# A change to a kernel

A Trainium2 kernel in raw Bass. Each change is traced through the code before it is run; then its result is given, and at the end why.

## The inputs

The reference program's inputs, by name, type and shape:

~~~text
L0_attn_x: float32 [8, 512, 128]
L0_attn_wq: float32 [128, 128]
L0_attn_wk: float32 [128, 128]
L0_attn_wv: float32 [128, 128]
L0_attn_wo: float32 [128, 128]
L0_ffn_Wg: float32 [8, 128]
L0_ffn_W1: float32 [8, 352, 128]
L0_ffn_W2: float32 [8, 128, 352]
L0_ffn_W3: float32 [8, 352, 128]
L1_attn_Wq: float32 [128, 128]
L1_attn_Wk: float32 [128, 128]
L1_attn_Wv: float32 [128, 128]
L1_attn_lambda_params: float32 [4]
L1_attn_g1: float32 [128]
L1_attn_g2: float32 [8]
L1_attn_g3: float32 [128]
L1_attn_W1: float32 [128, 128]
L1_attn_W2: float32 [128, 128]
L1_ffn_router_w: float32 [160, 128]
L1_ffn_expert_bias: float32 [160]
L1_ffn_w_gate: float32 [160, 64, 128]
L1_ffn_w_down: float32 [160, 128, 64]
L1_ffn_w_gate_shared: float32 [64, 128]
L1_ffn_w_down_shared: float32 [128, 64]
~~~

## The kernel

This version passes the check below. Parts that the changes do not touch are left out, as marked.

~~~python
import concourse.bass as bass
from concourse import mybir
from contextlib import ExitStack
import numpy as np
F32 = mybir.dt.float32
BF16 = mybir.dt.bfloat16
I32, U32 = mybir.dt.int32, mybir.dt.uint32
ALU = mybir.AluOpType
ACT = mybir.ActivationFunctionType
AX = mybir.AxisListType
P = 128
D = 128
NB = 8
L = 512
T = L // P
H = 16
HD = D // H
E0, HID0 = 8, 352
E1, INTER = 160, 64
TOPK1 = 8
PART = 4
TERMS = 4
CH = 3
# ... lines 24 to 30 stand in the diff
Q = 4
SG = E1 // Q
MORE_PAGES = L * TOPK1 // P
FIRST_PAGES = E1 + MORE_PAGES
LAST_DYNAMIC = E1 + (NB - 1) * MORE_PAGES
LAST_STATIC = LAST_DYNAMIC + MORE_PAGES
NJ = LAST_STATIC + E1
NG = NJ // Q
# ... lines 39 to 43 left out
LAMBDA_INIT = 0.8 - 0.6 * float(np.exp(-0.3 * 0))
SCALE1 = 1.0 / float(np.sqrt(D // 2))
PER_BATCH = dict(
# ... lines 47 to 53 stand in the diff
    x_loaded=16, xr_loaded=16, x1_stored=16, xn1T_stored=16, scattered=8 * T * TOPK1, scattered_b=8 * T * TOPK1,
    dve_link=0, pool_link=T * TOPK1 // PART + 2,
# ... lines 56 to 65 left out
    def next(self, name, by=1):
        self.count[name] += by
        for names in self.readers.values():
            if name in names:
                names.remove(name)
        return self.sems[name][0], self.value(name, self.count[name])
# ... lines 72 to 84 left out
STREAM0 = ("xg0_loaded", "xt0_ps", "xt0_ready", "g_ps", "up_ps", "silu_ready", "h0_ready", "y0_ps", "y0_ready", "y0_st0", "y0_st1",
           "w0_in0", "w0_in1", "w0_in2", "ew_ready", "idx0_ready", "scat0", "shift0_ready", "took0", "comb_in", "comb_ready")
def page_at(k):
# ... lines 88 to 97 stand in the diff
                     (49 + 10 * t, "scores_a"), (50 + 10 * t, "mask_a"), (52 + 10 * t, "scores_b"), (53 + 10 * t, "mask_b"),
# ... lines 99 to 113 stand in the diff
        table.setdefault(54 + 10 * t, []).append(("weights_b", t))
    for at, names in ATTENTION.items():
# ... lines 116 to 125 stand in the diff
    "xg0", "xg1", "xg2", "xt_ps", "xt_ready", "gt_ps", "h_ready", "ht_ps", "ht_ready", "y_ps", "y_ready", "yst0", "yst1", "yst2",
    "xin_loaded", "qkv_ps", "elu_ready", "ex_ready", "mixed", "a_ready", "aT_ps", "aT_ready", "h1_ps", "gl_ready", "o1_ps", "s1_ready",
# ... lines 128 to 131 left out
GATHER0 = FIRST_PAGES // Q
GSTEP = MORE_PAGES // Q
# ... lines 134 to 136 left out
for b in range(NB - 1):
    ORDER += range(GATHER0 + GSTEP * b, GATHER0 + GSTEP * (b + 1))
    FOR_GATHER.append(len(ORDER))
    first = LAST_STATIC // Q + sum(BESIDE[:b])
# ... lines 141 to 145 left out
FIXED = [g < SG or g >= LAST_STATIC // Q for g in ORDER]
TURNED = [k - sum(FIXED[:k]) for k in range(NG + 1)]
DYNAMIC = [k for k in range(NG) if not FIXED[k]]
# ... lines 149 to 155 stand in the diff
    return (0, T, b + 1) if b < NB - 1 else (*ENDS[part], NB + part)
def plan(slot, *items):
# ... lines 158 to 180 left out
for b in range(1, NB):
# ... lines 182 to 184 left out
    w0, w1, w2, w3 = (4, 7, 10, 14) if b < NB - 1 else (4, 5, 6, 8)
# ... lines 186 to 193 left out
    plan(base + w1, ("weigh", b, 1))
    if more:
        plan(base + w1, ("mix", c, 2))
# ... lines 197 to 205 left out
        plan(base + w3, ("end", b, 0))
plan(PERIOD7 + 5, ("end", NB - 1, 0))
# ... lines 208 to 214 stand in the diff
    for s in table.get(u, []):
        name, t = s if isinstance(s, tuple) else (s, 0)
        if kind(name, t) in want:
            yield name, t
def build(nc, a, out):
    ctx, first = ExitStack(), ExitStack()
    with ctx:
        def sb(name, shape, dt=F32):
            return first.enter_context(nc.sbuf_tensor(name, shape, dt))
        def keep(name, shape, dt=F32):
            return ctx.enter_context(nc.sbuf_tensor(name, shape, dt))
        def dram(name, shape, dt=F32):
            return nc.dram_tensor(name, shape, dt, kind="Internal").ap()
        wff = keep("wff", [P, GZ // 2 + 3 * E0 * HPAD])
        wgz = wff[:, 0:GZ]
        w1_0, w3_0, w2_0 = (wff[:, GZ // 2 + i * E0 * HPAD:GZ // 2 + (i + 1) * E0 * HPAD] for i in range(3))
        w2_0 = w2_0.rearrange("p (u d) -> p u d", u=E0 * CH)
        wd_1 = keep("wd_1", [P, E1 // 2 * D])
        parts0, at0 = [], 0
        for n in (PAGES0 + 1) * D, RW0 * WCOLS, 2 * Q * P, 3 * HPAD, 2 * Q * D:
# ... lines 235 to 237 left out
        xg0 = parts0[0].rearrange("p (g q d) -> p g q d", q=Q, d=D)
        wdyn = parts0[1].rearrange("p (r c) -> p r c", r=RW0)
        xT0 = parts0[2].rearrange("p (a c) -> p a c", a=2)
        h0 = parts0[3].rearrange("p (r c) -> p r c", r=3)
        ys0 = parts0[4].rearrange("p (a q d) -> p a q d", a=2, q=Q)
        wgs, wds = keep("wgs", [P, INTER]), keep("wds", [INTER, D])
        wqkv1, wf1, wf2 = keep("wqkv1", [P, 3 * D]), keep("wf1", [P, D]), keep("wf2", [P, D])
        g1c, g2r, g3r, lam = keep("g1c", [P, 1]), keep("g2r", [P, HD]), keep("g3r", [P, D]), keep("lam", [P, 4])
        coef, lw = keep("coef", [P, HD]), keep("lw", [P, 4])
        g2w, g2q, g23 = keep("g2w", [P, D]), keep("g2q", [P, HD]), keep("g23", [P, D])
        ident, zero = keep("ident", [P, P]), keep("zero", [P, D])
        silu_table = keep("silu_table", [1, 1], BF16)
        neg_half, pause, ppause = keep("neg_half", [P, H]), keep("pause", [P, 1]), keep("ppause", [P, 1])
        r1all, nr1all = keep("r1all", [P, NB, T]), keep("nr1all", [P, NB, T])
        w8all, idxy = keep("w8all", [P, NB, T * TOPK1]), keep("idxy", [P, NB, T * 8], U32)
        idx, xn1 = keep("idx", [P, T * 8], U32), keep("xn1", [P, T, D])
        tabi = keep("tabi", [P, 2, JB])
        xs, xn0 = sb("xs", [P, T, D]), sb("xn0", [P, T, D])
        wqkv0, xn0Tn = sb("wqkv0", [P, 3 * D]), sb("xn0Tn", [P, L])
        wo0, wr0 = sb("wo0", [P, D]), sb("wr0", [P, E0])
        cosr, sinr = sb("cosr", [P, T, HD]), sb("sinr", [P, T, HD])
# ... lines 259 to 265 left out
        pl0, pl1, p80, cmp0, ejr0 = sb("pl0", [P, T, E0]), sb("pl1", [P, T, E0]), sb("p80", [P, T, 8]), sb("cmp0", [P, MORE0, E0]), sb("ejr0", [P, MORE0])
        eq0, w20n, w20 = sb("eq0", [P, T, 2, E0]), sb("w20n", [P, T, 2]), sb("w20", [P, T, 2])
# ... lines 268 to 274 stand in the diff
        kp, states = sb("kp", [P, 2, D]), sb("states", [P, T, D])
        qkT, qm = sb("qkT", [P, 2 * P]), sb("qm", [P, 4, P])
        dn, oT = sb("dn", [P, T * H]), sb("oT", [P, L])
        wr1, bias1 = sb("wr1", [P, E1]), sb("bias1", [P, E1])
        before, onesb = sb("before", [P, P], BF16), sb("onesb", [P, P], BF16)
# ... lines 280 to 283 left out
        att = sb("att", [P, 4, 4 * P])
        attf = att[:].rearrange("p g c -> p (g c)")
        xr, x1n, xn1Tn = sb("xr", [P, T, D]), sb("x1n", [P, T, D]), sb("xn1Tn", [P, L])
        ms1, r1, s8 = sb("ms1", [P, T]), sb("r1", [P, T]), sb("s8", [P, T])
        w8, terms = sb("w8", [P, T, TOPK1]), sb("terms", [P, TERMS, E1])
# ... lines 289 to 304 left out
        xg, xT = keep("xg", [P, RX, Q, D]), keep("xT", [P, 2, Q * P])
        h, hT = keep("h", [P, 2, Q * P]), keep("hT", [P, 2, Q * P])
        ys, y8 = keep("ys", [P, RY, Q, D]), keep("y8", [P, RG, TOPK1, D])
        tabs = keep("tabs", [1, 2, JB * P], I32)
        xin, xsh = keep("xin", [P, L]), keep("xsh", [P, L])
        neg, pos1, v1 = keep("neg", [P, T, 2 * D]), keep("pos1", [P, T, 2 * D]), keep("v1", [P, T, D])
        prod, kv, kvc = keep("prod", [P, 2, HD * D]), keep("kv", [P, 2, HD * HD]), keep("kvc", [P, 2, HD * HD])
        at1, sq, sqg = keep("at1", [P, T * H, HD]), keep("sq", [P, T * H, HD]), keep("sqg", [P, T * H, HD])
        sh2, inv = keep("sh2", [P, T * H]), keep("inv", [P, T * H])
        ms, hms, rt, rsd = (keep(n, [P, T * H + T]) for n in ("ms", "hms", "rt", "rsd"))
        bits = keep("bits", [P, T * H + T], I32)
        a1b, a1T = keep("a1b", [P, T, D]), keep("a1T", [P, L])
        gl = a1T
        s1b, sg = keep("s1b", [P, RS, T, D]), keep("sg", [INTER, L])
        x1f, og = keep("x1f", [P, T, D]), keep("og", [P, T, D])
        rows = dram("rows", (NJ * P, D))
        y_d = dram("y_rows", (NJ * P, D))
        rows0, y0_d = dram("rows0", ((PAGES0 + 1) * P, D)), dram("y0_rows", ((PAGES0 + 1) * P, D))
        x1_d = dram("x1_d", (NB, P, T, D))
        xn1T_d = dram("xn1T_d", (NB, P, L))
        gy = ctx.enter_context(nc.psum_tensor("GY", [P, 2, 512], F32))
        G = [gy[:, 0, :], gy[:, 1, :]]
        ps = {n: ctx.enter_context(nc.psum_tensor(n, [P, 512], F32)) for n in ("B", "V", "ACC", "U", "X0", "X1")}
        B, V = ps["B"], ps["V"]
        ACC, U, X0, X1 = ps["ACC"], ps["U"], ps["X0"], ps["X1"]
        XT, HP, HTP, A0, A1, A2 = U, B, ACC, X0, X1, V
        def summed(b, t):
# ... lines 332 to 338 stand in the diff
        two = {n: ctx.enter_context(nc.semaphore(n)) for n in STAGE2}
        early = [(ident, "ident"), (wr0, "wr0"), (c0, "c0"), (before, "before"), (onesb, "onesb")]
        small = [(wqkv0, "wqkv0"), (cosr, "cosr"), (sinr, "sinr"),
# ... lines 342 to 346 left out
        block = ctx.enter_context(nc.Block())
        def layer0(seen, fori, f0):
            f0(-2, {"pre1"})
            f0(-1, {"pre1", "pre2"})
            f0(0, {"att", "pre1", "pre2"})
# ... lines 352 to 361 stand in the diff
        def pages_of(b):
            if not isinstance(b, int) or 0 <= b < NB - 1:
                return range(PAGES0)
            return range(PAGES0 - AHEAD0, PAGES0) if b == -1 else range(PAGES0 - AHEAD0) if b == NB - 1 else range(0)
        def weights_in(b, j):
            return b * (16 * len(range(j % RW0, MORE0, RW0))) + 16 * (j // RW0 + 1)
        def turns_of(b):
            if not isinstance(b, int) or 0 <= b < NB - 1:
                return (0, 1, 2, 3)
            return (2, 3) if b == -1 else (0, 1) if b == NB - 1 else ()
        def page_count(b, k):
            return b * PAGES0 + (AHEAD0 + k + 1)
        UP = [(U, B)[k % 2] for k in range(PAGES0 - 1)] + [ACC]
        def settled(eng, seen, name, by=1):
            if seen.count[name]:
                eng.wait_ge(sem[name], seen.value(name, seen.count[name]))
            seen.next(name, by)
        @block.sync
        def _(sp):
# ... lines 381 to 384 left out
            for t, n in early:
                sp.dma_start(t[:], a[n]).then_inc(loaded["early"], 16)
            for t, n in ((w1_0, "w1_0"), (w3_0, "w3_0"), (w2_0, "w2_0")):
                sp.dma_start(t, a[n]).then_inc(loaded[n], 16)
            for t, n in small:
                sp.dma_start(t[:], a[n]).then_inc(loaded["small"], 16)
            load(xr[:], x_v[0], "xr_loaded")
            sp.wait_ge(once["zero_ready"], 1)
            def clear(pages_d, first, n, name):
                sp.dma_start(pages_d.rearrange("(j p) d -> p j d", p=P)[:, bass.ds(first, n), :], zero[:].unsqueeze(1).broadcast_to([P, n, D]))\
                    .then_inc(loaded[name], 16)
            clear(rows0, 0, PAGES0 + 1, "zeros0")
# ... lines 397 to 406 stand in the diff
            def store0(b, k, g):
                upto(sp, "y0_ready", page_count(b, k))
                n = TURN_PAGES[g]
                sp.dma_start(y0_v[g][:, 0:n, :], ys0[:, g % 2, 0:n, :]).then_inc(r0[f"y0_st{g % 2}"], 16)
            def weights0(table, js):
                _, es = nc.values_load_multi_w_load_instructions(
                    table[0:1, js[0]:js[-1] + 1], engines=[mybir.EngineType.SP], min_val=0, max_val=E0 - 1,
# ... lines 414 to 429 stand in the diff
                    if last:
                        clear(rows, LAST_DYNAMIC, NJ - LAST_DYNAMIC, "zeros7")
                    else:
# ... lines 433 to 451 stand in the diff
                if "pre1" in want:
                    sp.wait_ge(*seen.next("xn0_ready"))
# ... lines 454 to 466 stand in the diff
            f0(0, {"att", "pre1", "pre2"})
            f0(1, {"res", "att", "pre1", "pre2"})
            with sp.Fori(2, NB - 3) as g:
                seen.loop(g, 2)
                f0(g, {"res", "att", "pre1", "pre2"})
                seen.loop_end(NB - 5)
            f0(NB - 3, {"res", "att", "pre1", "pre2"}, more_x=False)
            f0(NB - 2, {"res", "att", "pre2"})
            f0(NB - 1, {"res", "att"})
            for h in range(2):
                upto(sp, f"y0_st{h}", 32 * NB)
            upto(sp, "y0_ps", PAGES0 * NB)
            sp.dma_start(wd_1[:], a["wd_1"]).then_inc(loaded["w1"], 16)
            rows_v = rows.rearrange("(g p q) d -> g p q d", q=Q, p=P)
            y_v = y_d.rearrange("(g p q) d -> g p q d", q=Q, p=P)
# ... lines 482 to 485 left out
            def load_rows(k):
                if k == FIRST_LAST:
                    for n in ("scattered", "scattered_b"):
                        sp.wait_ge(sem[n], 8 * T * TOPK1 * NB)
                    sp.wait_ge(loaded["zeros7"], 16)
# ... lines 491 to 505 left out
            def seam(s):
                if s == STORE_X1:
                    sp.wait_ge(sem["x1_ready"], NB)
                    load(x1_d[NB - 1], x1n[:], "x1_stored")
                if s == STORE_XN1:
                    sp.wait_ge(sem["xn1T_ready"], NB)
                    load(xn1T_d[NB - 1], xn1Tn[:], "xn1T_stored")
                if s == FIRST_INPUTS:
                    sp.wait_ge(sem["x1_stored"], 16 * NB)
                    sp.wait_ge(sem["xn1T_stored"], 16 * NB)
                    sp.wait_ge(once["first_done"], 1)
                    load_xin(0)
                    load_end(0)
# ... lines 519 to 525 stand in the diff
            load_rows(1)
            for s in range(LAST_SLOT):
                if s + 2 < NG:
# ... lines 529 to 546 left out
        def _(pe):
# ... lines 548 to 652 left out
            def s_xn1_T(t):
                pe.wait_ge(*seen.next("xn1_ready"))
# ... lines 655 to 657 left out
            def s_router1(t):
                pe.wait_ge(*seen.next("xn1T_ready"))
# ... lines 660 to 665 left out
                last.then_inc(sem["lg1_ps"], 1)
# ... lines 667 to 686 left out
            steps = {n[2:]: f for n, f in locals().items() if n.startswith("s_")}
            def others(table, u, want):
                for name, t in beside(table, u, want):
                    if name in steps:
                        steps[name](t)
            def turn0(b, j):
                g = TURN_OF[j]
                upto(pe, "xg0_loaded", b * 16 + (16 if j < 2 else 32))
                if j == 0:
                    upto(pe, "y0_ready", page_count(b, -1))
                upto(pe, "xt0_ready", b * 4 + (2 + j))
# ... lines 698 to 700 left out
            def first_two(b, k, which, bank):
                p = page_at(k)
                x = xT0[:, p // Q % 2, p % Q * P:(p % Q + 1) * P]
                for c in range(CH):
                    if p < E0:
                        w = (w1_0, w3_0)[which][:, p * HPAD + c * P:p * HPAD + (c + 1) * P]
                    else:
                        w = wdyn[:, (p - E0) % RW0, which * HPAD + c * P:which * HPAD + (c + 1) * P]
                    last = nc.tensor.matmul(bank[:, c * P:(c + 1) * P], w, x, start=True, stop=True)
# ... lines 710 to 716 stand in the diff
                first_two(b, k, 0, G[k % 2])
            def up0(b, k):
                if k == PAGES0 - 1:
                    upto(pe, "xt0_ready", b * 4 + 6)
                else:
                    upto(pe, "y0_ready", page_count(b, k - 2 if k > 1 else k - 3))
                first_two(b, k, 1, UP[k])
            def down0(b, k):
                p = page_at(k % PAGES0)
                upto(pe, "h0_ready", page_count(b, k))
                for c in range(CH):
                    w = w2_0[:, p * CH + c, :] if p < E0 else wdyn[:, (p - E0) % RW0, 2 * HPAD + c * P:2 * HPAD + (c + 1) * P]
                    last = nc.tensor.matmul(UP[k][:, HPAD:HPAD + D], h0[:, k % 3, c * P:(c + 1) * P], w, start=(c == 0), stop=(c == CH - 1))
                last.then_inc(r0["y0_ps"], 1)
            def f0(b, want):
                ks = pages_of(b)
                for s in range(SPAN0 * PAGES0):
                    k, part = divmod(s, SPAN0)
                    if isinstance(b, int) and b == 0 and s == SMALL_FROM:
                        pe.wait_ge(loaded["small"], 16 * len(small))
                    if isinstance(b, int) and b == -1:
                        for at, n in ((SPAN0 * ks[0], "w1_0"), (SPAN0 * ks[0] + 2, "w3_0"), (SPAN0 * (ks[0] + 1) + 4, "w2_0")) if ks else ():
                            if s == at:
                                pe.wait_ge(loaded[n], 16)
                    if k in ks and part == 0:
                        gate0(b, k)
                    if k in ks and part == 2:
                        up0(b, k)
                    if part == 4 and (k - 1 in ks or (k == 0 and 0 in ks)):
                        down0(b, k - 1)
                    others(steps_of(b), s, want)
                    if s in TURNS0 and TURNS0[s] in turns_of(b):
                        turn0(b, TURNS0[s])
            pe.wait_ge(loaded["early"], 16 * len(early))
            pe.wait_ge(once["const_ready"], 1)
            layer0(seen, pe.Fori, f0)
            upto(pe, "silu_ready", NB * PAGES0)
            upto(pe, "h0_ready", NB * PAGES0)
            upto(pe, "y0_ready", NB * PAGES0)
            pe.wait_ge(loaded["w1"], 48)
# ... lines 757 to 770 left out
            def gate(k):
# ... lines 772 to 774 left out
                if k == 0:
                    pe.wait_ge(loaded["wg"], 16)
                for i in range(WG_PARTS, 2 * WG_PARTS):
                    if k == SG * i // (2 * WG_PARTS):
                        pe.wait_ge(loaded[f"wg{i}"], 16)
# ... lines 780 to 849 left out
            def d_shared_up(b, t):
# ... lines 851 to 853 left out
                nc.tensor.matmul(A2[0:INTER, :], wgs[:], xsh[:], start=True, stop=True).then_inc(two["sg_ps"], 1)
# ... lines 855 to 882 left out
        def _(act):
            seen = Seen(sems)
            def copy(dst, src, after, name):
                if after:
                    act.wait_ge(*seen.next(after))
                nc.scalar.activation(dst, src, ACT.Copy).then_inc(sem[name], 1)
            def s_xn0T_copy(t):
                settled(act, seen, "rot_ready")
# ... lines 891 to 894 left out
            def s_rot(t):
                act.wait_ge(*seen.next("xn0T_ready"))
                settled(act, seen, "qkv0_ps", T)
                nc.scalar.activation(xn0T[:], xn0Tn[:], ACT.Copy).then_inc(sem["rot_ready"], 1)
# ... lines 899 to 902 left out
            def s_qkT_copy(t):
                copy(qkT[:], X1[:, 0:2 * P], "qkT0_ps", "qkT0_ready")
                for r in range(4):
                    last = nc.scalar.activation(qm[:, r, :], X1[:, 0:P], ACT.Copy, scale=headm[:, r:r + 1])
                last.then_inc(sem["qm_ready"], 1)
                act.wait_ge(sem["v0_ready"], seen.value("v0_ready", seen.count["v0_ready"] + T))
                for g in range(4):
                    last = nc.scalar.activation(vpad_v[:, g, :, g, :], v0[:, t, :].rearrange("p (r c m) -> p r c m", r=4, c=4)[:, :, g, :], ACT.Copy)
# ... lines 911 to 916 left out
            def s_s0(t):
                settled(act, seen, "pT0_ready")
                copy(sT0[:].rearrange("p t d -> p (t d)"), X0[:, :], "sT0_ps", "sT0_ready")
            def s_res_comb(t):
                upto(act, "took0", here[0] * 128)
                settled(act, seen, "x1_ready")
                for t in range(T):
                    last = nc.scalar.activation(gT[:, t, :], y2[:, t, 0, :], ACT.Copy, scale=w20[:, t, 0:1])
                last.then_inc(r0["comb_in"], 1)
            def s_res_silu(t):
                upto(act, "comb_ready", here[0])
                nc.scalar.activation(gT[:], gT[:], ACT.Silu).then_inc(sem["gT0_ready"], 1)
# ... lines 929 to 934 stand in the diff
                nc.scalar.activation(pr, place, ACT.Sigmoid).then_inc(sem["probs_ready"], 1)
            def s_table_row(t):
                act.wait_ge(once["row_ps"], 1)
                nc.scalar.activation(tabs[:].rearrange("a f j -> a (f j)"), X1[0:1, 0:2 * JB * P], ACT.Copy).then_inc(once["row_ready"], 1)
            steps = {n[2:]: f for n, f in locals().items() if n.startswith("s_")}
            def others(table, u, want):
                for name, t in beside(table, u, want):
                    if name in steps:
                        steps[name](t)
            here = [0]
            def copy_x0(b, j):
                upto(act, "xt0_ps", b * 4 + (3 + j))
                upto(act, "up_ps", page_count(b, LAST_UP[j]))
                n = TURN_PAGES[TURN_OF[j]] * P
                nc.scalar.activation(xT0[:, TURN_OF[j] % 2, 0:n], ACC[:, 0:n], ACT.Copy).then_inc(r0["xt0_ready"], 1)
            def silu0(b, k):
                upto(act, "g_ps", page_count(b, k))
                upto(act, "y0_ps", page_count(b, k - 3))
                nc.scalar.activation(h0[:, k % 3, :], G[k % 2][:, 0:HPAD], ACT.Silu).then_inc(r0["silu_ready"], 1)
            def copy_y0(b, k):
                p = page_at(k % PAGES0)
                upto(act, "y0_ps", page_count(b, k))
                if p % Q == 0:
                    g = p // Q
                    upto(act, f"y0_st{g % 2}", b * 32 + (16 * (g // 2) if k < PAGES0 - AHEAD0 else 32))
                nc.scalar.activation(ys0[:, p // Q % 2, p % Q, :], UP[k][:, HPAD:HPAD + D], ACT.Copy).then_inc(r0["y0_ready"], 1)
            def f0(b, want):
                here[0] = b
                ks = pages_of(b)
                for s in range(SPAN0 * PAGES0):
                    k, part = divmod(s, SPAN0)
                    if isinstance(b, int) and b == 0 and s == SMALL_FROM:
                        act.wait_ge(loaded["small"], 16 * len(small))
                    if k in ks and part == 1:
                        silu0(b, k)
                    if part == 5 and (k - 1 in ks or (k == 0 and 0 in ks)):
                        copy_y0(b, k - 1)
                    others(steps_of(b), s, want)
                    if s - 1 in TURNS0 and TURNS0[s - 1] in turns_of(b):
                        copy_x0(b, TURNS0[s - 1])
                    if isinstance(b, int) and b == 0 and s == 44:
                        act.wait_ge(once["coef_in"], 2)
                        nc.scalar.activation(lw[:, 2:4], lw[:, 0:2], ACT.Exp).then_inc(once["coef_exp"], 1)
            layer0(seen, act.Fori, f0)
            here[0] = NB
            def copy_x(n):
# ... lines 981 to 983 left out
                nc.scalar.activation(xT[:, n % 2, :], XT[:, :], ACT.Copy).then_inc(two["xt_ready"], 1)
# ... lines 985 to 992 left out
            def copy_h(k):
# ... lines 994 to 997 left out
                nc.scalar.activation(hT[:, d % 2, :], HTP[:, :], ACT.Copy).then_inc(two["ht_ready"], 1)
            def copy_y(k):
# ... lines 1000 to 1002 left out
                if FIXED[k]:
                    nc.scalar.activation(ys[:, k % RY, :, :].rearrange("p (a b) d -> p b a d", b=2),
                                         gy[:, :, 0:2 * D].rearrange("p b (a d) -> p b a d", d=D), ACT.Copy).then_inc(two["y_ready"], 1)
# ... lines 1006 to 1020 left out
            def d_a_T(b, t):
                act.wait_ge(two["aT_ps"], b + 1)
                nc.scalar.activation(a1T[:], A0[:, :], ACT.Copy).then_inc(two["aT_ready"], 1)
# ... lines 1024 to 1041 left out
            steps["res_comb"](0)
            steps["res_silu"](0)
            for s in range(LAST_SLOT):
# ... lines 1045 to 1054 left out
                for name in SEAM.get(s, []):
                    if name in steps:
                        steps[name](0)
# ... lines 1058 to 1061 left out
        def _(pool):
# ... lines 1063 to 1077 left out
            def scatter(first_part, end):
                for part in range(first_part, end):
                    name = ("scattered", "scattered_b")[part % 2]
                    if part > 1:
                        pool.wait_ge(sem[name], seen.value(name, seen.count[name] + 16 * PART * (part // 2)))
# ... lines 1083 to 1092 stand in the diff
            def s_scatter_c(t):
                scatter(*NEW_PARTS["scatter_c"])
                for name in ("scattered", "scattered_b"):
                    seen.next(name, 8 * T * TOPK1)
            def s_scatter0(t):
                b = here[0]
                upto(pool, "idx0_ready", b + 2)
                upto(pool, "xg0_loaded", b * 16 + 16)
                if isinstance(b, int) and b == -1:
                    pool.wait_ge(loaded["zeros0"], 32)
                waited("pool_link")
                for t in range(T):
                    for k in range(2):
                        pool.indirect_dma_start(rows0, bass.IndirectOffsetOnAxis(ap=idx0n[:, t, k:k + 1], axis=0), xn0[:, t, :], None)\
                            .then_inc(r0["scat0"], 16)
            def s_gather0(t):
                b = here[0]
# ... lines 1110 to 1114 left out
                for t in range(T):
                    for k in range(2):
                        pool.indirect_dma_start(y2[:, t, k, :], None, y0_d[:, :], bass.IndirectOffsetOnAxis(ap=idx0[:, t, k:k + 1], axis=0))\
                            .then_inc(r0["took0"], 16)
            here = [0]
            steps = {n[2:]: f for n, f in locals().items() if n.startswith("s_")}
            def others(n, table, want):
                for u in range(n):
                    for name, t in beside(table, u, want):
                        if name in steps:
                            steps[name](t)
            nc.gpsimd.memset(zero[:], 0.0).then_inc(once["zero_ready"], 1)
            nc.gpsimd.memset(neg_half[:], -0.5).then_inc(once["neg_ready"], 1)
# ... lines 1128 to 1139 stand in the diff
                    pool.wait_ge(two[f"yst{r}"], 16 * len(range(r, FOR_GATHER[b], RY)))
                for t in range(T):
# ... lines 1142 to 1144 left out
                    if i:
                        pool.wait_ge(two[f"gath{(i - 1) % RG}"], 16 * TOPK1 * ((i - 1) // RG + 1))
                    for k in range(TOPK1):
                        pool.indirect_dma_start(y8[:, i % RG, k, :], None, y_d[0:groups * Q * P, :], bass.IndirectOffsetOnAxis(
                            ap=idxy[:, b, t * 8 + k:t * 8 + k + 1], axis=0)).then_inc(two[f"gath{i % RG}"], 16)
        @block.vector
        def _(dve):
# ... lines 1152 to 1214 left out
            here = [0]
# ... lines 1216 to 1230 left out
            def s_place0b(t):
                rank = X1[:, 0:T * E0].rearrange("p (t e) -> p t e", t=T)
# ... lines 1233 to 1236 left out
                nc.vector.tensor_tensor(pl1[:], rank, e_first.unsqueeze(1).broadcast_to([P, T, E0]), ALU.add).then_inc(sem["rank0_read"], 1)
# ... lines 1238 to 1321 left out
            def mask(g):
                dve.wait_ge(*seen.next("sc_ps"))
                nc.vector.tensor_tensor(att[:, g, :].rearrange("p (r i) -> p r i", r=4),
# ... lines 1325 to 1333 left out
            def s_res_comb(t):
                upto(dve, "took0", here[0] * 128)
                upto(dve, "comb_in", here[0])
                join()
                for t in range(T):
                    last = nc.vector.scalar_tensor_tensor(gT[:, t, :], y2[:, t, 1, :], w20[:, t, 1:2], gT[:, t, :], ALU.mult, ALU.add)
                last.then_inc(r0["comb_ready"], 1)
            def s_res_gate(t):
                dve.wait_ge(*seen.next("gT0_ready"))
                dve.wait_ge(*seen.next("sT0_ready"))
                nc.vector.tensor_tensor(gT[:], sT0[:], gT[:], ALU.mult).then_inc(sem["pT0_ready"], 1)
            def s_res_add(t):
                dve.wait_ge(*seen.next("pT0_ready"))
                dve.wait_ge(*seen.next("xr_loaded", 16))
                settled(dve, seen, "x1_stored", 16)
                nc.vector.tensor_tensor(x1n[:], xr[:], gT[:], ALU.add).then_inc(sem["x1_ready"], 1)
# ... lines 1350 to 1357 stand in the diff
                link(nc.vector.tensor_tensor(ms1[:], ms1[:], mv[:, :, 1], ALU.mult))
                join()
# ... lines 1360 to 1363 left out
            def s_probs1(t):
                dve.wait_ge(*seen.next("lg1_ps"))
# ... lines 1366 to 1430 left out
            def s_place_e(t):
# ... lines 1432 to 1437 left out
                join()
                dve.wait_ge(*seen.next("chosen_ready"))
# ... lines 1440 to 1445 stand in the diff
                join()
                p8f = p8[:].rearrange("p t k -> p (t k)")
# ... lines 1448 to 1450 left out
                link(nc.vector.tensor_scalar(pos_q[:], pos[:], 7, Q - 1, ALU.arith_shift_right, ALU.bitwise_and))
                join()
                link(nc.vector.scalar_tensor_tensor(pos_r[:], pos_p[:], float(Q - 1), pos[:], ALU.mult, ALU.add))
                join()
                nc.vector.scalar_tensor_tensor(idx[:], pos_q[:], 1.0 - P, pos_r[:], ALU.mult, ALU.add).then_inc(sem["idx_ready"], 1)
# ... lines 1456 to 1471 left out
            def s_weights_b(t):
                weigh8(t, 1)
                if t == T - 1:
                    join()
                    link(nc.vector.tensor_tensor(w8all[:, batch[0], :].rearrange("p (t k) -> p t k", t=T), w8[:],
                                                 s8[:].unsqueeze(2).broadcast_to([P, T, TOPK1]), ALU.mult))
            steps = {n[2:]: f for n, f in locals().items() if n.startswith("s_")}
            def others(table, u, want):
                for name, t in beside(table, u, want):
                    if name in steps:
                        steps[name](t)
            def hs0(b, k):
                upto(dve, "silu_ready", page_count(b, k))
                upto(dve, "up_ps", page_count(b, k))
                nc.vector.tensor_tensor(h0[:, k % 3, :], h0[:, k % 3, :], UP[k][:, 0:HPAD], ALU.mult).then_inc(r0["h0_ready"], 1)
            def f0(b, want):
                batch[0] = b - 1
                here[0] = b
                ks = pages_of(b)
                for s in range(SPAN0 * PAGES0):
                    k, part = divmod(s, SPAN0)
                    if isinstance(b, int) and b == 0 and s == SMALL_FROM:
                        dve.wait_ge(loaded["small"], 16 * len(small))
                    if k in ks and part == 4:
                        hs0(b, k)
                    others(steps_of(b), s, want)
                    if isinstance(b, int) and b == 0 and s in COEF:
                        COEF[s]()
# ... lines 1500 to 1526 left out
            dve.wait_ge(loaded["early"], 16 * len(early))
# ... lines 1528 to 1640 left out
            def d_weigh(b, t):
                i = b * T + t
                y = y8[:, i % RG, :, :]
                dve.wait_ge(two[f"gath{i % RG}"], 16 * TOPK1 * (i // RG + 1))
# ... lines 1645 to 1667 left out
def kernel(**inputs):
# ... lines 1669 to 1680 left out
    def rows(v):
# ... lines 1682 to 1698 left out
    wgz = _np.zeros((P, E1 // 2, 3, INTER), dtype=f4)
# ... lines 1700 to 1744 left out
~~~

## The check

Each version is built for the chip and then run in the instruction-level simulator with its race detector on. The run must end, and the outputs must be finite and agree with the reference within bounds. A version can fail by a data race, a semaphore race, a deadlock, NaN or inf, wrong values, a read of memory that it has not written, or a refusal by the build. The simulator fills memory that was never written with NaN and refuses most reads of bytes that still belong to an earlier tile.

## Change 1, to the kernel above

~~~diff
--- before.py
+++ after.py
@@ -24,7 +24,7 @@
 HPAD = CH * P
 MORE0 = 7
 PAGES0 = E0 + MORE0
-AHEAD0 = 4
+AHEAD0 = 6
 SPAN0 = 6
 RW0 = 3
 WCOLS = 3 * HPAD
@@ -47,7 +47,7 @@
     xn0_ready=1, xn0T_ps=1, xn0T_ready=1, lg0_ps=1, e0_in=1, e0_ready=1, rot_ready=1, chosen0_ready=1, rank0_ps=1, rank0_read=1,
     qkv0_ps=T, rope_ready=T, v0_ready=T, qk0_ready=T, kp_ready=1, cum_ps=1, cum_read=1, qn_ready=1, states_ps=1, states_ready=1,
     qkT0_ps=T, qkT0_ready=T, qm_ready=T, vpad_ready=T, sc_ps=4 * T, at_ready=4 * T, av_ps=T, oT_ready=1, sT0_ps=1, sT0_ready=1,
-    gT0_ready=1, pT0_ready=1, x1_ready=1, xn1_ready=1, xn1T_ps=1, xn1T_ready=1, lg1_ps=1,
+    gT0_ready=1, pT0_ready=1, x1_ready=1, xn1_ready=1, xs1_ready=1, xn1T_ps=1, xn1T_ready=1, lg1_ps=1,
     lg1a_ready=1, lg1b_ready=1, probs_ready=1, chosen_ready=1, rank_ps=1, ranka_read=1, rankb_read=1, run_ready=1,
     places_ready=1, idx_ready=1,
     rsq_in=3, rsq_ready=3,
@@ -88,10 +88,11 @@
     return k + AHEAD0 if k < PAGES0 - AHEAD0 else k + AHEAD0 - PAGES0
 def users(k):
     return k - 1 if k == 0 else k - 2
-TURNS0 = {19: 0, 43: 1, 62: 2, 80: 3}
+TURNS0 = {7: 0, 31: 1, 50: 2, 73: 3}
 TURN_OF = {0: 2, 1: 3, 2: 0, 3: 1}
 TURN_PAGES = (4, 4, 4, 3)
-LAST_UP = (-1, 3, 7, 10)
+PAGE0_OF = [PAGES0 - AHEAD0, PAGES0 - AHEAD0 + Q, 2 * Q - AHEAD0, 3 * Q - AHEAD0]
+LAST_UP = (PAGE0_OF[1] - 1 - PAGES0, PAGE0_OF[2] - 1, PAGE0_OF[3] - 1, PAGES0 - AHEAD0 - 1)
 ATTENTION = {40: ["kp"], 41: ["outer", "cum"], 42: ["den_a"], 43: ["states", "den_b"], 85: ["oT_copy"], 87: ["wo", "s0"]}
 for t in range(T):
     for at, name in ((32 + 2 * t, "qkv0"), (33 + 2 * t, "rope"), (45 + 10 * t, "qk_T"), (46 + 10 * t, "qkT_copy"),
@@ -99,15 +100,15 @@
                      (55 + 10 * t, "av")):
         ATTENTION.setdefault(at, []).append((name, t))
 STEPS = {0: ["res_comb"], 1: ["res_silu", "rank0"], 2: ["res_gate"], 3: ["res_add", "shift0"], 4: ["place0a"], 5: ["place0b"], 6: ["res_norm"],
-         7: ["place0c"], 9: ["res_r1"], 10: ["scatter0"], 11: ["xn1_T", "xn1T_copy"], 12: ["router1"], 13: ["probs1"], 14: ["place0d"],
+         7: ["place0c"], 9: ["res_r1"], 10: ["scatter0"], 11: ["xn1_T", "xn1T_copy"], 12: ["router1", "scatter_c"], 13: ["probs1"], 14: ["place0d"],
          15: ["topk1a"], 18: ["topk1b"], 20: ["topk1c"], 21: ["rank"],
-         22: ["place_a"], 25: ["place_b"], 27: ["place_c"], 31: ["place_d"], 35: ["place_e"], 39: ["place_f"], 40: ["scatter"],
-         44: ["table"], 48: ["rot"], 58: ["norm0a"], 60: ["scatter_b"], 61: ["norm0b"], 66: ["xn0_T"], 67: ["xn0T_copy"],
-         76: ["gather0", "router0", "exp0"], 77: ["scatter_c"], 79: ["topk0a"], 83: ["topk0b"]}
+         22: ["place_a"], 25: ["place_b"], 27: ["place_c"], 31: ["place_d"], 35: ["place_e"], 39: ["place_f", "xn1_copy"], 40: ["scatter"],
+         44: ["table"], 48: ["rot"], 58: ["norm0a"], 61: ["norm0b"], 64: ["gather0"], 65: ["scatter_b"], 66: ["xn0_T"], 67: ["xn0T_copy"],
+         76: ["router0", "exp0"], 79: ["topk0a"], 83: ["topk0b"]}
 LAST_STEPS = {0: ["res_comb"], 1: ["res_silu"], 2: ["res_gate"], 3: ["res_add", "shift0"], 6: ["res_norm"], 9: ["res_r1"],
-              11: ["xn1_T", "xn1T_copy"], 12: ["router1"], 13: ["probs1", "topk1a"], 14: ["topk1b"], 15: ["topk1c"], 16: ["rank"],
-              17: ["place_a"], 18: ["place_b"], 21: ["place_c"], 22: ["place_d"], 25: ["place_e"], 26: ["place_f"], 27: ["scatter", "scatter_b", "scatter_c"],
-              30: ["table"], 76: ["gather0"]}
+              11: ["xn1_T", "xn1T_copy"], 12: ["router1", "scatter_c"], 13: ["probs1", "topk1a"], 14: ["topk1b"], 15: ["topk1c"], 16: ["rank"],
+              17: ["place_a"], 18: ["place_b"], 21: ["place_c"], 22: ["place_d"], 25: ["place_e"], 26: ["place_f", "xn1_copy"], 27: ["scatter"],
+              30: ["table"], 64: ["gather0"], 65: ["scatter_b"]}
 for table in (STEPS, LAST_STEPS):
     for t in range(T):
         table.setdefault(47 + 10 * t, []).append(("weights_a", t))
@@ -116,10 +117,11 @@
         table.setdefault(at, [])[:0] = names
 RES = {"res_comb", "res_silu", "res_gate", "res_add", "res_norm", "res_r1", "xn1_T", "xn1T_copy", "router1", "probs1",
        "topk1a", "topk1b", "topk1c", "rank", "place_a", "place_b", "place_c", "place_d", "place_e", "place_f", "table", "weights_a", "weights_b",
-       "scatter", "scatter_b", "scatter_c"}
+       "xn1_copy", "scatter", "scatter_b"}
 PRE1 = {"norm0a", "norm0b", "xn0_T", "xn0T_copy", "router0", "exp0", "topk0a", "topk0b"}
 PRE2 = {"rank0", "place0a", "place0b", "place0c", "place0d", "scatter0", "rot"}
-NEW_PARTS = {"scatter": (0, 4), "scatter_b": (4, 7), "scatter_c": (7, 8)}
+LATE = {"scatter_c"}
+NEW_PARTS = {"scatter": (0, 3), "scatter_b": (3, 4), "scatter_c": (4, 8)}
 SMALL_FROM = 29
 GZ = E1 // 2 * 3 * INTER
 STAGE2 = (
@@ -149,7 +151,7 @@
 FIRST_LAST = ORDER.index(LAST_DYNAMIC // Q)
 FIRST_LAST = min(FIRST_LAST, ORDER.index(LAST_STATIC // Q))
 WG_PARTS = 5
-SEAM = {2: ["xn1_T"], 3: ["xn1T_copy"], 5: ["router1"], 6: ["probs1"], 10: ["rank"], 26: ["table_row"]}
+SEAM = {2: ["xn1_T"], 3: ["xn1T_copy"], 5: ["router1"], 6: ["probs1"], 9: ["xn1_copy"], 10: ["rank"], 26: ["table_row"]}
 STORE_X1, STORE_XN1, FIRST_INPUTS = 2, 5, 25
 AFTER = {}
 def ends(b, part):
@@ -208,7 +210,7 @@
 plan(PERIOD7 + 6, ("end", NB - 1, 1), ("finish", NB - 1, 0))
 plan(PERIOD7 + 8, ("end", NB - 1, 2), ("finish", NB - 1, 1), ("finish", NB - 1, 2))
 def kind(name, t):
-    return "res" if name in RES else "pre1" if name in PRE1 else "pre2" if name in PRE2 else "att"
+    return "res" if name in RES else "pre1" if name in PRE1 else "pre2" if name in PRE2 else "late" if name in LATE else "att"
 def steps_of(b):
     return LAST_STEPS if isinstance(b, int) and b >= NB - 1 else STEPS
 def beside(table, u, want):
@@ -268,7 +270,7 @@
         pos0, pos0_p, pos0_q = (sb(n, [P, T, 2], I32) for n in ("pos0", "pos0_p", "pos0_q"))
         pos0_r, idx0n, idx0 = sb("pos0_r", [P, T, 2]), sb("idx0n", [P, T, 2], U32), sb("idx0", [P, T, 2], U32)
         ewn, ew = sb("ewn", [P, MORE0], I32), sb("ew", [P, MORE0], I32)
-        y2 = sb("y2", [P, T, 2, D])
+        y2, xs1 = sb("y2", [P, T, 2, D]), sb("xs1", [P, T, D])
         rA, rB, rr = sb("rA", [P, 2 * D]), sb("rB", [P, 2 * D]), sb("rr", [P, 2 * D])
         qk, v0, vpad = sb("qk", [P, 2, T, D]), sb("v0", [P, T, D]), sb("vpad", [P, 4, 4, 32])
         vpad_v = vpad[:].rearrange("p g r (c m) -> p g r c m", m=HD)
@@ -332,7 +334,7 @@
             return (A2 if b < NB - 1 else (A2, XT, HP, HTP)[t])[:, t * D:(t + 1) * D]
         sems = {n: (ctx.enter_context(nc.semaphore(n)), LINKS.get(n, per)) for n, per in PER_BATCH.items()}
         sem = {n: s for n, (s, _) in sems.items()}
-        loaded = {n: ctx.enter_context(nc.semaphore(f"{n}_loaded")) for n in ("early", "small", "w1_0", "w3_0", "w2_0", "zeros0", "wg", "wg5", "wg6", "wg7", "wg8", "wg9", "w1", "zeros", "zeros7")}
+        loaded = {n: ctx.enter_context(nc.semaphore(f"{n}_loaded")) for n in ("early", "small", "w1_0", "w3_0", "w2_0", "zeros0", "zeros_a", "wg", "wg5", "wg6", "wg7", "wg8", "wg9", "w1", "zeros", "zeros7")}
         once = {n: ctx.enter_context(nc.semaphore(n)) for n in ("const_ready", "zero_ready", "coef_in", "coef_exp", "neg_ready",
                                                                 "tab_ready", "row_ps", "row_ready", "first_done")}
         r0 = {n: ctx.enter_context(nc.semaphore(n)) for n in STREAM0}
@@ -352,10 +354,10 @@
             f0(1, {"res", "att", "pre1", "pre2"})
             with fori(2, NB - 2) as g:
                 seen.loop(g, 2)
-                f0(g, {"res", "att", "pre1", "pre2"})
+                f0(g, {"res", "att", "pre1", "pre2", "late"})
                 seen.loop_end(NB - 4)
-            f0(NB - 2, {"res", "att", "pre2"})
-            f0(NB - 1, {"res", "att"})
+            f0(NB - 2, {"res", "att", "pre2", "late"})
+            f0(NB - 1, {"res", "att", "late"})
         def upto(eng, name, count):
             if not isinstance(count, int) or count > 0:
                 eng.wait_ge(r0[name], count)
@@ -397,10 +399,12 @@
             sp.dma_start(y0_d.rearrange("(g p q) d -> g p q d", q=Q, p=P)[Q - 1][:, Q - 1, :], zero[:]).then_inc(loaded["zeros0"], 16)
             sp.wait_ge(*seen.next("xn0_ready"))
             load(xs[:], x_v[1], "x_loaded")
-            clear(rows, 0, FIRST_PAGES, "zeros")
-            sp.dma_start(wgz[:, 0:GZ // 2], a["wgz"][:, 0:GZ // 2]).then_inc(loaded["wg"], 16)
-            for t, n in ((wgs, "wgs"), (wds, "wds")):
-                sp.dma_start(t[:], a[n]).then_inc(loaded["w1"], 16)
+            def clear_first(i):
+                clear(rows, FIRST_PAGES // 4 * i, FIRST_PAGES // 4, "zeros_a")
+            def second_layer():
+                sp.dma_start(wgz[:, 0:GZ // 2], a["wgz"][:, 0:GZ // 2]).then_inc(loaded["wg"], 16)
+                for t, n in ((wgs, "wgs"), (wds, "wds")):
+                    sp.dma_start(t[:], a[n]).then_inc(loaded["w1"], 16)
             rows0_v = rows0.rearrange("(g p q) d -> p g q d", q=Q, p=P)
             y0_v = y0_d.rearrange("(g p q) d -> g p q d", q=Q, p=P)
             w0_v = a["w0e"].rearrange("(e p) c -> p e c", p=P)
@@ -414,16 +418,17 @@
                     skip_runtime_bounds_check_because="the table's experts are held below E0")
                 return es
             def load_w0(b, j, e):
-                upto(sp, "y0_ps", page_count(b, j + 1) if j >= RW0 else page_count(b - 1, PAGES0 - AHEAD0 - 1))
+                upto(sp, "y0_ps", page_count(b, E0 + j - RW0 - AHEAD0) if j >= RW0 else page_count(b - 1, PAGES0 - AHEAD0 - 1))
                 sp.dma_start(wdyn[:, j % RW0:j % RW0 + 1, :], w0_v[:, bass.ds(e, 1), :]).then_inc(r0[f"w0_in{j % RW0}"], 16)
             def f0(b, want, more_x=True):
                 last = isinstance(b, int) and b == NB - 1
-                if "att" in want:
-                    store0(b, -1, 0)
                 if "res" in want:
                     sp.wait_ge(*seen.next("x1_ready"))
                     load(x1_d[b - 1], x1n[:], "x1_stored")
                     load(xr[:], x_v[b], "xr_loaded")
+                if "att" in want:
+                    store0(b, PAGE0_OF[1] - 1 - PAGES0, 0)
+                if "res" in want:
                     sp.wait_ge(*seen.next("xn1T_ready"))
                     load(xn1T_d[b - 1], xn1Tn[:], "xn1T_stored")
                     upto(sp, "shift0_ready", b + 1)
@@ -433,19 +438,21 @@
                         clear(rows, (b - 1) * MORE_PAGES + FIRST_PAGES, MORE_PAGES, "zeros")
                 if "att" in want:
                     if "res" not in want:
+                        clear_first(1)
                         upto(sp, "shift0_ready", b + 1)
                     es = weights0(ew, range(RW0, MORE0))
+                    store0(b, PAGE0_OF[2] - 1, 1)
                     load_w0(b, 3, es[0])
-                    store0(b, 3, 1)
                     load_w0(b, 4, es[1])
-                if "att" in want:
+                    if "res" not in want:
+                        clear_first(2)
                     load_w0(b, 5, es[2])
                 if "pre2" in want:
                     upto(sp, "scat0", (b + 2) * (16 * 2 * T))
                     sp.dma_start(xg0, rows0_v).then_inc(r0["xg0_loaded"], 16)
                 if "att" in want:
                     load_w0(b, 6, es[3])
-                    store0(b, 7, 2)
+                    store0(b, PAGE0_OF[3] - 1, 2)
                 if last:
                     for i in range(WG_PARTS, 2 * WG_PARTS):
                         load_wg(i)
@@ -454,13 +461,18 @@
                     if more_x:
                         load(xs[:], x_v[b + 3], "x_loaded")
                 if "att" in want:
-                    store0(b, 10, 3)
+                    store0(b, PAGES0 - AHEAD0 - 1, 3)
+                    if "res" not in want:
+                        clear_first(3)
+                        second_layer()
+                if isinstance(b, int) and b == -1:
+                    clear_first(0)
                 if "pre2" in want:
                     es = weights0(ewn, range(RW0))
                     for j in range(RW0):
                         load_w0(b + 1, j, es[j])
             def load_wg(i):
-                upto(sp, ("g_ps", "g_ps", "up_ps", "up_ps", "y0_ps")[i - WG_PARTS], page_count(NB - 1, 3))
+                upto(sp, ("g_ps", "g_ps", "up_ps", "up_ps", "y0_ps")[i - WG_PARTS], page_count(NB - 1, 2 * Q - AHEAD0 - 1))
                 part = slice(GZ * i // (2 * WG_PARTS), GZ * (i + 1) // (2 * WG_PARTS))
                 sp.dma_start(wgz[:, part], a["wgz"][:, part]).then_inc(loaded[f"wg{i}"], 16)
             f0(-1, {"pre1", "pre2"})
@@ -519,7 +531,8 @@
                     sp.dma_start(x1f[:], x1_d[0]).then_inc(two["x1f_loaded"], 16)
             for n in ("scattered", "scattered_b"):
                 sp.wait_ge(sem[n], 8 * T * TOPK1 * (NB - 1))
-            sp.wait_ge(loaded["zeros"], 16 * (NB - 1))
+            sp.wait_ge(loaded["zeros"], 16 * (NB - 2))
+            sp.wait_ge(loaded["zeros_a"], 64)
             sp.wait_ge(sem["qkv0_ps"], T * NB)
             sp.wait_ge(sem["rot_ready"], NB)
             load_rows(0)
@@ -710,7 +723,7 @@
                 last.then_inc(r0[("g_ps", "up_ps")[which]], 1)
             def gate0(b, k):
                 p = page_at(k)
-                upto(pe, "xt0_ready", b * 4 + (2 if k < 4 else 3 if k < 8 else 4 if k < 11 else 5))
+                upto(pe, "xt0_ready", b * 4 + 2 + sum(k >= PAGE0_OF[TURN_OF[j]] for j in range(4)))
                 if p >= E0:
                     upto(pe, f"w0_in{(p - E0) % RW0}", weights_in(b, p - E0))
                 upto(pe, "silu_ready", page_count(b, users(k)))
@@ -929,6 +942,11 @@
             def s_xn1T_copy(t):
                 settled(act, seen, "xn1T_stored", 16)
                 copy(xn1Tn[:], X1[:, :], "xn1T_ps", "xn1T_ready")
+            def s_xn1_copy(t):
+                act.wait_ge(*seen.next("xn1_ready"))
+                settled(act, seen, "scattered", 8 * T * TOPK1)
+                settled(act, seen, "scattered_b", 8 * T * TOPK1)
+                nc.scalar.activation(xs1[:], xn1[:], ACT.Copy).then_inc(sem["xs1_ready"], 1)
             def s_probs1(t):
                 act.wait_ge(*seen.next("lg1a_ready"))
                 act.wait_ge(*seen.next("lg1b_ready"))
@@ -1083,10 +1101,13 @@
                     waited("pool_link")
                     for j in range(part * PART, (part + 1) * PART):
                         t, k = divmod(j, TOPK1)
-                        pool.indirect_dma_start(rows, bass.IndirectOffsetOnAxis(ap=idx[:, t * 8 + k:t * 8 + k + 1], axis=0), xn1[:, t, :], None)\
+                        pool.indirect_dma_start(rows, bass.IndirectOffsetOnAxis(ap=idx[:, t * 8 + k:t * 8 + k + 1], axis=0), xs1[:, t, :], None)\
                             .then_inc(sem[name], 16)
             def s_scatter(t):
                 pool.wait_ge(*seen.next("idx_ready"))
+                pool.wait_ge(*seen.next("xs1_ready"))
+                if isinstance(here[0], int) and here[0] == 1:
+                    pool.wait_ge(loaded["zeros_a"], 64)
                 scatter(*NEW_PARTS["scatter"])
             def s_scatter_b(t):
                 scatter(*NEW_PARTS["scatter_b"])
@@ -1128,12 +1149,13 @@
             pool.wait_ge(once["neg_ready"], 1)
             def f0(b, want):
                 here[0] = b
-                if "res" in want:
-                    pool.wait_ge(loaded["zeros"], b * 16)
+                if "res" in want and not (isinstance(b, int) and b == 1):
+                    pool.wait_ge(loaded["zeros"], b * 16 - 16)
                 others(SPAN0 * PAGES0, steps_of(b), want)
             layer0(seen, pool.Fori, f0)
             pool.wait_ge(loaded["zeros7"], 16)
-            others(SPAN0 * PAGES0, LAST_STEPS, {"res"})
+            others(SPAN0 * PAGES0, LAST_STEPS, {"res", "late"})
+            steps["scatter_c"](0)
             for b in range(NB):
                 groups = GATHER0 + GSTEP * b if b < NB - 1 else NG
                 for r in range(RY):
@@ -1350,8 +1372,7 @@
                 dve.wait_ge(*seen.next("x1_ready"))
                 norm_ask(x1n)
             def s_res_norm(t):
-                settled(dve, seen, "scattered", 8 * T * TOPK1)
-                settled(dve, seen, "scattered_b", 8 * T * TOPK1)
+                settled(dve, seen, "xs1_ready")
                 norm_take(x1n, xn1, "xn1_ready")
                 link(nc.vector.tensor_tensor(ms1[:], rs[:], rs[:], ALU.mult))
                 join()
@@ -1440,6 +1461,8 @@
                 nc.vector.tensor_tensor(place, place, chosen, ALU.mult).then_inc(sem["places_ready"], 1)
             def s_place_f(t):
                 dve.wait_ge(*seen.next("places_ready"))
+                settled(dve, seen, "scattered", 8 * T * TOPK1)
+                settled(dve, seen, "scattered_b", 8 * T * TOPK1)
                 nc.vector.memset(pause[:], 0.0)
                 for t in range(T):
                     link(nc.vector.max(p8[:, t, :], place[:, t, :]))
~~~

### Trace

1. Hunks in order.
- `AHEAD0` goes 4→6.
- A semaphore `xs1_ready=1` is added.
- `TURNS0`, `PAGE0_OF` and `LAST_UP` change when `xT0` slots are refilled.
- `STEPS`, `LAST_STEPS`, `RES`, `LATE`, `NEW_PARTS` and `kind` split the scatter into 3, 1 and 4 parts. The 4-part piece is "late".
- `SEAM` gains `9: ["xn1_copy"]`.
- `xs1` is allocated with `sb`, [P,T,D].
- `zeros_a` is added, and `layer0` wants gain "late".
- SP: `clear_first`, `second_layer`, `load_w0` waits, `store0` places, `load_wg`, seam waits.
- PE: `gate0` counts. ACT: `s_xn1_copy`. Pool: the scatter reads `xs1`, with new waits and a tail call. DVE: `res_norm` settles `xs1_ready`, and `place_f` settles the scatters.

2. Page map: PAGES0 = 15. k=0..8 gives pages 6..14, and k=9..14 gives pages 0..5. `PAGE0_OF` = [9, 13, 2, 6] and `LAST_UP` = (-3, 1, 5, 8). Turn 0 puts group 2 in `xT0` slot 0, whose earlier group 0 ends at k=12 of the previous round, which is -3. Turn 1 replaces group 1, ending with page 7 at k=1. Turn 2 replaces group 2, ending at k=5. Turn 3 replaces group 3, ending at k=8. All four agree.

3. `gate0`: k=0 needs 4b+2, k=2 needs 4b+3, k=6 needs 4b+4, k=9 needs 4b+5, k=13 needs 4b+6. For b=-1, k=9 needs 1 and k=13 needs 2, and the two turns of `turns_of(-1)` give exactly these. PE issues the turns at s=7, 31, 50 and 73, before s=12, 36, 54 and 78. ACC as `UP[14]` is guarded by `b * 4 + 6`, and turn 0 by `y0_ready` at page -1, which is copied at s=5.

4. `wdyn`: expert j runs at k=j+2 and its slot's last user at k=j-1; `E0 + j - RW0 - AHEAD0` = j-1. For j=3 the wait is k=2 and the use k=5; for j=6 the wait is k=5 and the use k=8. Is `xg0` overwritten before turn 1 reads it? The load follows SP's wait in `load_w0(b, 5, ...)` on `y0_ps` of k=4, issued by PE at s=34, after turn 1 at s=31. The Trainium skill (TensorE page) says matmuls complete in program order, so this closes.

5. `y0_d`: group 0 is now complete at k=-3, before the round begins. Could its store overtake `gather0` of the previous batch? SP first waits `x1_ready`; that add follows `comb_ready`, which follows `took0` at 128b. In f0(0) there was no earlier gather. `copy_y0` for page 8 waits for 32b+16, which the group 0 store supplies; page 12 gets the same from group 1; pages 0 and 4 need 32b+32, supplied by groups 2 and 3. No cycle: `x1_ready` comes from s=3 and its consumer is at s=23. The `gather0` waits themselves are left out.

6. Clearing: FIRST_PAGES = 160+32 = 192, in four pieces of 48. Piece 0 is issued in f0(-1) and pieces 1, 2, 3 in f0(0), so `zeros_a` reaches 64. f0(1) to f0(6) give six `zeros`, matching `16 * (NB - 2)`. Pool in f0(b), b≥2, waits 16(b-1), the clears through f0(b-1), which cover batch b-1's pages. In f0(1) the wait is `zeros_a` 64. Closed.

7. Scatter counts: each batch makes 32 DMAs, 256 on each of two semaphores. f0(1) issues parts 0..3 of batch 0, and f0(2) issues parts 4..7 at s=12 and only then calls `seen.next`. Seven late pieces are consumed in f0(2)..f0(7) plus the tail's `others`; the eighth is `steps["scatter_c"](0)`. The waits for part≥2 use the un-advanced count, so they agree. Inside the Fori each iteration still advances by 256.

8. Steady-state `idx` and `xs1`: ACT at s=39 of f0(2) waits for 256 before rewriting `xs1`, and pool's late scatter at s=12 does not depend on that. `place_f` waits the same before rewriting `idx`. `res_norm` waits `xs1_ready` before rewriting `xn1`; PE's read of `xn1` is covered too, because ACT took `xn1T_ps` before its copy. Each read has its guard.

9. `load_wg` waits for k=1, since `2 * Q - AHEAD0 - 1` = 1. That is page 7, the last static-expert page, so `wff` is free. `w1` still counts 48.

10. Seam: is `xs1` still its own memory then? The scatters used to read `xn1`, declared `keep("xn1", [P, T, D])`, and `idx` is also `keep`. The new source is `y2, xs1 = sb("y2", ...), sb("xs1", ...)`, and `sb` enters the stack `first`. The buffers after the left-out lines, `xg`, `xT`, `h`, `hT`, `ys`, `y8` and onward, are `keep` allocations following the `sb` group. The SP waits on `qkv0_ps` and `rot_ready` before `load_rows(0)` fit reuse of the bytes of `wqkv0` and `xn0Tn`. The close of `first` itself is in lines left out.

11. Position: before `xs1` the printed `sb` buffers are `xs` 2 KiB, `xn0` 2, `wqkv0` 1.5, `xn0Tn` 2, `wo0` 0.5, small ones, and `y2` 4. That is about 12 KiB plus whatever the left-out lines 259-265 hold. In the new layout `xT`, `h` and `hT` take 4 KiB each, behind `xg` (three slots by its semaphores, 6 KiB) and before `ys` and `y8`. Bytes from 6 KiB to beyond 24 KiB are page buffers. `xs1` most probably falls there.

12. Is its last use over before these writes? `SEAM` runs `xn1_copy` in slot 9, inside `for s in range(LAST_SLOT)`, when `copy_x` and `copy_y` are already cycling. Pool then reads `xs1` with 32 scatters, some of them issued by `steps["scatter_c"](0)` at the very end. SP and ACT page work waits only for `8 * T * TOPK1 * (NB - 1)`, seven batches. The eighth is waited for only in `load_rows(FIRST_LAST)`.

13. Could `first_done` protect a placement further up? SP needs it at slot 25 before `load_xin(0)`. Its increment is left out and unchanged; no added line makes it wait for `scattered` at batch 8. `y2` next door is safe because `res_comb` and `res_silu` finish on ACT before the slot loop; `xs1` has no such wait.

14. Weighing: the page schedule, store order, clears and counters close. The open fault is lifetime: `xs1` belongs to the first layer's memory yet is written in slot 9 and read by the last batch's scatters while second-layer buffers occupy that memory. An ACT write or DMA read of those bytes is then unordered with page traffic, and the race detector would report it before any value is compared. The left-out allocation lines leave some doubt. The forecast is a data race on SBUF in the seam.

Verdict before the run: it fails with a data race (chance of passing: 27 in 100).

### Result

The version failed with a data race.

~~~text
RaceCondition: Single-core race (core 0)
WRITE(xs1) without proper synchronization with prior op READ(ys) that updates yst0 to 48, but this WRITE only waited on yst0 >= 32. The prior op is SDMA packets on HWDGE queue of SP (qSPDynamicHW) engines 0,1,2,3,4,5,6,7,8,9,10,11,12,13,14,15 (#195 on engine 0).
Prior Instruction I-655 :  SP DMACopy wait:S[y_ready]>=7 out=[dt.float32@y_rows_set+393216:[[512, 128], [1, 512]]] in=[dt.float32@ys_set:[[1536, 128], [1, 512]]] queue=qSPDynamicHW mode=Copy oob_is_err=True cce_op=AluOpType.bypass single_packet=False ant_dge_precooked=True  update:S[yst0]+=16
Current Instruction I-10970 : ACT Activation wait:S[scattered_b]>=1792 out=[dt.float32@xs1_set:[[512, 128], [1, 512]]] in=[dt.float32@xn1_set:[[512, 128], [1, 512]], 0, 1, 0] func=ActivationFunctionType.Copy  update:S[xs1_ready]++1
~~~

## Trying a fix

Steps 10 to 12 found it: `xs1` shares bytes with `ys`; SP's store after `y_ready` 7 takes `yst0` to 48, while ACT's copy, seeing 32, waits only for `scattered_b` 1792. The repair tried is memory that outlives `first`, like `xn1`.

~~~diff
--- before.py
+++ after.py
@@ -253,5 +253,5 @@
         r1all, nr1all = keep("r1all", [P, NB, T]), keep("nr1all", [P, NB, T])
         w8all, idxy = keep("w8all", [P, NB, T * TOPK1]), keep("idxy", [P, NB, T * 8], U32)
-        idx, xn1 = keep("idx", [P, T * 8], U32), keep("xn1", [P, T, D])
+        idx, xn1, xs1 = keep("idx", [P, T * 8], U32), keep("xn1", [P, T, D]), keep("xs1", [P, T, D])
         tabi = keep("tabi", [P, 2, JB])
         xs, xn0 = sb("xs", [P, T, D]), sb("xn0", [P, T, D])
@@ -271,5 +271,5 @@
         pos0_r, idx0n, idx0 = sb("pos0_r", [P, T, 2]), sb("idx0n", [P, T, 2], U32), sb("idx0", [P, T, 2], U32)
         ewn, ew = sb("ewn", [P, MORE0], I32), sb("ew", [P, MORE0], I32)
-        y2, xs1 = sb("y2", [P, T, 2, D]), sb("xs1", [P, T, D])
+        y2 = sb("y2", [P, T, 2, D])
         rA, rB, rr = sb("rA", [P, 2 * D]), sb("rB", [P, 2 * D]), sb("rr", [P, 2 * D])
         qk, v0, vpad = sb("qk", [P, 2, T, D]), sb("v0", [P, T, D]), sb("vpad", [P, 4, 4, 32])
~~~

With `keep`, no page buffer shares bytes with `xs1`, and the later `sb` buffers return to their old offsets relative to the second layer's. The first layer's total stays the same; the second layer's grows by 2 KiB. Its printed buffers, with likely ring depths, come to about 202 KiB before that, under the 208 KiB usable. Left-out allocations or a second hidden fault remain the risks, but a pass is more likely. Chance of passing: 80 in 100.

The patched version passed the check.

The run confirms that giving `xs1` `keep` memory removes the race, and that the second layer still fits; the patched version was not run on a chip. The patch cures the fault and adds no wait; it gives up 2 KiB of second-layer room. The forecast's total used guessed ring depths. The cause's "waits only for `scattered_b` 1792" is false: `s_xn1_copy` also waits on `xn1_ready` and `scattered`. The printed lines do not show whether another place within `first`, with waits that order the reuse of its bytes, would also have served.

## Why change 1 failed

The deciding rule comes from the code and the message: memory released from `first` needs an ordering before any reuse. Before the change the scatters read `xn1`, a `keep` buffer. A chip could be harmed: the Trainium skill's DMA page makes the full completion count the proof that a transfer is done, and the store could send `xn1` data to `y_rows`. Later `ys` writes would likely also spoil `xs1`.

The trace in hindsight. Steps 10 to 12 decided it. Steps 11 and 12 rested on left-out allocation lines and guessed the placement ("most probably falls there"). The result settles this by naming `ys`, and with it step 13's doubt. The trace named no single partner buffer. The scatters' late reads of `xs1` against page writes, the fault's other half, were not run separately. The patched version has neither half, and it keeps the page map, clears and scatter counts that steps 2 to 9 went through.

To carry over. When a change adds a staging buffer to a kernel that releases one phase's memory to the next, find the buffer's last write and read, the seam and tail calls included, and check that its allocation outlives them or that waits order them against every other use of the same bytes.
